# A change to a kernel

A Trainium2 kernel in Tile for eight cores. Each change is traced through the code before it is run; then its result is given, and at the end why.

## The inputs

From the reference program:

~~~python
kernel_name = 'mk_vit_tower_d2_tok_img512_r4_e273f9'
~~~

The reference program's inputs, by name, type and shape, before any split over the cores:

~~~text
x: bfloat16 [128, 2, 104, 104]
L0_tok_gamma: bfloat16 [10, 104, 104]
L0_tok_beta: bfloat16 [10, 104, 104]
L0_tok_W: bfloat16 [128, 10, 8, 8]
L0_tok_b: bfloat16 [128]
L0_attn_positions: bfloat16 [256, 128]
L0_attn_scales: bfloat16 [256]
L0_attn_values: bfloat16 [256, 128]
L0_attn_W_out: bfloat16 [128, 128]
L0_attn_b_out: bfloat16 [128]
L0_ffn_weight: bfloat16 [128, 128]
L1_ffn_router_w: bfloat16 [64, 128]
L1_ffn_bias: bfloat16 [64]
L1_ffn_shared_w_gate: bfloat16 [2, 64, 128]
L1_ffn_shared_w_up: bfloat16 [2, 64, 128]
L1_ffn_shared_w_down: bfloat16 [2, 128, 64]
L1_ffn_w_gate: bfloat16 [64, 64, 128]
L1_ffn_w_up: bfloat16 [64, 64, 128]
L1_ffn_w_down: bfloat16 [64, 128, 64]
~~~

## The kernel

This version passes the check below.

~~~python
import numpy as np
import concourse.bass as bass
from concourse import mybir
FP = mybir.dt.float32
BF = mybir.dt.bfloat16
HF = mybir.dt.float16
FR = mybir.dt.float32r
AL = mybir.AluOpType
AF = mybir.ActivationFunctionType
AX = mybir.AxisListType
NB = 16
NP = 169
T = NB * NP
U = 338
NU = T // U
TT = 114
TO = (0, 112, 224)
E = 64
CAP = 4056.0
GRP = [list(range(8))]
GU = 128
LP = NB * 2 * 1352 + 2 * GU
def input_shard_spec():
    return {"x": (("core_a", "core_b", "hbm"), None, None, None)}
def kernel(tc, ins, outs):
    nc = tc.nc
    out = outs[0]
    V, S, G, PE, SY = nc.vector, nc.scalar, nc.gpsimd, nc.tensor, nc.sync
    outf = out[:, :, :].rearrange("b t d -> (b t) d")
    mask_np = np.ones((80, 117), np.float32)
    for s in range(5):
        for dy in range(8):
            m = np.ones(117, np.float32)
            if s in (1, 2) and dy >= 4:
                m[12] = 0
            if s in (3, 4) and dy < 4:
                m[0] = 0
            if s in (1, 3):
                m[13:17] = 0
            if s in (2, 4):
                m[113:] = 0
            for cc in range(2):
                mask_np[s * 16 + cc * 8 + dy] = m
    ind_np = np.zeros((128, 3, 16), np.float32)
    for p in range(128):
        b, q = p // 8, p % 4
        ind_np[p, 0, b] = 1
        ind_np[p, 1, b] = float(q == 0)
        ind_np[p, 2, b] = float(q == 3)
    utr_np = (np.arange(338)[None, :] >= np.arange(TT)[:, None]).astype(np.float32)
    tri_np = np.zeros((8, 64, 8), np.float32)
    for k in range(8):
        tri_np[k, :, :k] = 1
    vv = np.ones(128) / np.sqrt(128.0)
    cen = np.eye(128) - np.outer(vv, vv)
    w_ = vv.copy()
    w_[127] -= 1.0
    rot = (np.eye(128) - 2.0 * np.outer(w_, w_) / (w_ @ w_)) @ cen
    rot[127, :] = 0
    rot_d = nc.inline_tensor(np.ascontiguousarray(rot.T).astype(np.float32), name="rot_d")
    row_np = np.zeros((1, 512), np.float32)
    row_np[0, 127] = 1
    row_np[0, 128:255] = 1
    row_np[0, 256:] = 1
    row_d = nc.inline_tensor(row_np.astype(mybir.dt.np(HF)), name="row_d")
    ident_d = nc.inline_tensor(np.eye(128, dtype=np.float32), name="ident_d")
    mask_d = nc.inline_tensor(mask_np.astype(mybir.dt.np(BF)), name="mask_d")
    ind_d = nc.inline_tensor(ind_np.reshape(128, 48), name="ind_d")
    utr_d = nc.inline_tensor(utr_np.astype(mybir.dt.np(BF)), name="utr_d")
    tri_d = nc.inline_tensor(tri_np, name="tri_d")
    scr = nc.dram_tensor("scr", (8, LP), BF)
    gbs = nc.dram_tensor("gbs", (2, 8, 13520), BF)
    gates_d = nc.dram_tensor("gates_d", (E, T), BF)
    SC = float(1.0 / np.sqrt(512.0))
    x = ins["x"]
    with tc.sbuf_pool(name="cst", bufs=1) as C:
        man = {mybir.EngineType.PE, mybir.EngineType.Activation, mybir.EngineType.DVE, mybir.EngineType.Pool}
        pro = tc.manual_schedule()
        pro.__enter__()
        zt = C.tile([8, GU], BF, name="zt")
        V.memset(zt[:], 0.0)
        natp = tc.sbuf_pool(name="nt", bufs=2, side="right")
        NT = natp.__enter__()
        xs2 = NT.tile([128, 2, 26, 104], BF, name="xs2", tag="nat")
        SY.dma_start(out=xs2[:, 0], in_=x[:, :, :, :].rearrange("b c (q y) x -> (b c q) y x", q=4))
        SY.dma_start(out=scr[:, GU:LP - GU].rearrange("d (r x) -> d r x", x=104),
                     in_=x[:, :, :, :].rearrange("b c (py dy) x -> dy (b c py) x", dy=8))
        identf = C.tile([128, 128], FP, name="identf")
        identb = C.tile([128, 128], BF, name="identb")
        identh = C.tile([128, 128], HF, name="identh")
        cmat = C.tile([128, 128], FR, name="cmat")
        S.dma_start(out=scr[:, 0:GU], in_=zt[:])
        S.dma_start(out=scr[:, LP - GU:], in_=zt[:])
        S.dma_start(out=identf[:], in_=ident_d[:, :])
        for k, nm_ in enumerate(("L0_tok_gamma", "L0_tok_beta")):
            G.dma_start(out=gbs[k].rearrange("d (r x) -> d r x", x=104), in_=ins[nm_][:, :, :].rearrange("c (py dy) x -> dy (c py) x", dy=8))
        onesm = C.tile([128, 128], BF, name="onesm")
        V.memset(onesm[:], 1.0 / 128)
        onesf = C.tile([128, 128], FP, name="onesf")
        V.memset(onesf[:], 1.0)
        onesm1 = C.tile([1, 128], BF, name="onesm1")
        V.memset(onesm1[:], 1.0)
        eps5 = C.tile([128, 1], FP, name="eps5")
        V.memset(eps5[:], 1e-5)
        lsc = C.tile([128, 1], FP, name="lsc")
        V.memset(lsc[:], float(0.5 * np.log(SC)))
        c01 = C.tile([128, 1], FP, name="c01")
        V.memset(c01[:], 0.1)
        e7 = C.tile([128, 1], FP, name="e7")
        V.memset(e7[:], 1e-7)
        VW = C.tile([128, 2, 128], HF, name="VW")
        VWc = C.tile([128, 2, 128], HF, name="VWc")
        wq = C.tile([128, 128], BF, name="wq")
        wcs = C.tile([128, 1], FP, name="wcs")
        rwT = C.tile([128, 64], BF, name="rwT")
        rb = C.tile([128, 64], BF, name="rb")
        WG = C.tile([128, 33, 128], BF, name="WG")
        WU = C.tile([128, 33, 128], BF, name="WU")
        WD = C.tile([128, 33, 128], BF, name="WD")
        h = C.tile([128, T], FR, name="h")
        hf = h[:].bitcast(FP)
        x2 = C.tile([128, T], FP, name="x2")
        x4 = C.tile([128, T], HF, name="x4")
        triT = C.tile([64, 8], FP, name="triT")
        am = C.tile([128, NU], FP, name="am")
        ga = C.tile([128, 4], FP, name="ga")
        utr = C.tile([TT, 338], BF, name="utr")
        psum = tc.psum_pool(name="ps", bufs=2)
        PS = psum.__enter__()
        def pmid(n):
            return PS.tile([128, 512], FP, name=n, tag="b", bufs=4)
        def ppc(n):
            return PS.tile([128, 512], FP, name=n, tag="pc", bufs=3)
        def schedule(gens, order, n=None):
            for g_ in gens:
                next(g_)
            for d in order[:n]:
                next(gens[int(d, 36)], None)
            assert n or all(next(g_, None) is None for g_ in gens)
        work = tc.sbuf_pool(name="wk", bufs=4)
        W = work.__enter__()
        def layernorm(sl, n, cm, bias=0.0):
            yield
            pc = ppc("pc")
            PE.matmul(pc[:, 0:n], cm[:], h[:, sl], start=True, stop=True)
            rs_ = yield from variance(pc, n, bias=bias)
            return pc, rs_
        def variance(pc, n, par=False, bias=0.0):
            yield
            sq = W.tile([128, U], HF, name="sq")
            S.activation(sq[:, 0:n], pc[:, 0:n], AF.Square)
            yield
            pv = PS.tile([128, 512], FP, name="pv", tag="v", bufs=1)
            rs_ = W.tile([128, U], FP, name="rs_")
            PE.matmul(pv[:, 0:n], onesm[:], sq[:, 0:n], start=True, stop=True)
            yield
            S.activation(rs_[:, 0:n], pv[:, 0:n], AF.Ln, bias=eps5[:])
            yield
            S.activation(rs_[:, 0:n], rs_[:, 0:n], AF.Exp, scale=-0.5, bias=bias)
            return rs_
        wap = tc.sbuf_pool(name="wa", bufs=3)
        WA = wap.__enter__()
        cvp = tc.sbuf_pool(name="cv", bufs=1)
        P = cvp.__enter__()
        wn = P.tile([128, 640], BF, name="wn")
        S.dma_start(out=wn[:], in_=ins["L0_tok_W"][:, :, :, :].rearrange("e c a b -> e (c a b)"))
        ind = P.tile([128, 3, 16], FP, name="ind")
        S.dma_start(out=ind[:], in_=ind_d[:, :].rearrange("p (a b) -> p a b", a=3))
        mk = P.tile([80, 1352], BF, name="mk")
        mkt = P.tile([80, 117], BF, name="mkt")
        S.dma_start(out=mkt[:], in_=mask_d[:, :])
        cmr = P.tile([128, 128], FR, name="cmr")
        cmr32 = P.tile([128, 128], FP, name="cmr32")
        S.dma_start(out=cmr32[:], in_=rot_d[:, :])
        pn = P.tile([128, 2, 128], BF, name="pn")
        S.dma_start(out=pn[:], in_=ins["L0_attn_positions"][:, :].rearrange("(a p) d -> p a d", p=128))
        S.preload_act_table_set("natural_log_exp_and_others")
        bcol = P.tile([128, 1], BF, name="bcol")
        row = P.tile([1, 512], HF, name="row")
        gam = P.tile([80, 1352], BF, name="gam")
        bet = P.tile([80, 1352], BF, name="bet")
        xgb = [P.tile([128, 2, 1352], HF, name=f"xgb{i}") for i in range(4)]
        x1b = [P.tile([128, U], HF, name=f"x1b{i}") for i in range(3)]
        wT = P.tile([128, 8, 128], BF, name="wT")
        V.memset(wT[:], 0.0)
        for i in range(4):
            V.memset(xgb[i][64:128], 0.0)
        for i in range(3):
            V.memset(x1b[i][:], 1.0)
        xt = P.tile([80, NB, 1352], BF, name="xt")
        sv = scr[:, :]
        def load_xt(b0, nb, q, lo=0, hi=18):
            k = 0
            for s, (ysh, xsh) in enumerate(((0, 0), (4, -4), (4, 4), (-4, -4), (-4, 4))):
                for cc in range(2):
                    for dyd, nd in (((0, 8),) if s == 0 else ((0, 4), (4, 4))):
                        ysrc = dyd + ysh
                        base = GU + (ysrc // 8) * 104 + xsh + cc * 1352 + b0 * 2704
                        a = bass.AP(tensor=sv.tensor, offset=(ysrc % 8) * LP + base, ap=[[LP, nd], [2704, nb], [1, 1352]])
                        p0 = s * 16 + cc * 8 + dyd
                        if lo <= k < hi:
                            q.dma_start(out=xt[p0:p0 + nd, b0:b0 + nb], in_=a)
                        k += 1
        load_xt(0, 4, SY, 0, 12)
        vn = P.tile([128, 2, 128], BF, name="vn")
        SY.dma_start(out=vn[:], in_=ins["L0_attn_values"][:, :].rearrange("(a p) d -> p a d", p=128))
        won = P.tile([128, 128], BF, name="won")
        SY.dma_start(out=won[:], in_=ins["L0_attn_W_out"][:, :])
        load_xt(0, 4, G, 12, 15)
        G.tensor_copy(identb[:], identf[:])
        G.tensor_copy(identh[:], identf[:])
        load_xt(0, 4, G, 15, 18)
        for k, t_ in enumerate((gam, bet)):
            G.dma_start(out=t_[:], in_=bass.AP(tensor=gbs[:, :, :].tensor, offset=k * 108160, ap=[[1352, 10], [13520, 8], [1, 1352]]))
        posT = P.tile([128, 256], HF, name="posT")
        onesq = P.tile([128, 256], HF, name="onesq")
        vT_ = P.tile([128, 384], BF, name="vT_")
        wnv = wn[:].rearrange("e (k dx) -> e k dx", dx=8)
        pw = PS.tile([128, 1024], BF, name="pw", tag="b", bufs=4)
        for dx in range(8):
            PE.transpose(pw[0:80, dx * 128:dx * 128 + 128], wnv[:, :, dx], identb[:])
        bo = P.tile([1, 128], BF, name="bo")
        SY.dma_start(out=bo[:], in_=ins["L0_attn_b_out"][:].rearrange("(o d) -> o d", o=1))
        sc1 = P.tile([128, 256], BF, name="sc1")
        SY.dma_start(out=sc1[:], in_=ins["L0_attn_scales"][:].rearrange("(o d) -> o d", o=1).to_broadcast([128, 256]))
        load_xt(4, 4, SY)
        load_xt(8, 8, SY)
        pid = SY.partition_id()
        SY.dma_start(out=triT[:], in_=tri_d[bass.ds(pid, 1), :, :].rearrange("o p f -> (o p) f"))
        SY.dma_start(out=utr[:], in_=utr_d[:, :])
        wf = P.tile([128, 128], BF, name="wf")
        SY.dma_start(out=wf[:], in_=ins["L0_ffn_weight"][:, :])
        rwn = P.tile([64, 128], BF, name="rwn")
        SY.dma_start(out=rwn[:], in_=ins["L1_ffn_router_w"][:, :])
        SY.dma_start(out=rb[:], in_=ins["L1_ffn_bias"][:].rearrange("(o d) -> o d", o=1).to_broadcast([128, 64]))
        st = P.tile([128, 2, 9], FP, name="st")
        xjunk = NT.tile([128, 26, 104], BF, name="xjunk", tag="nat")
        S.activation(xs2[:, 1], xs2[:, 0], AF.Square, accum_out=st[:, 1, 0:1])
        S.activation(xjunk[:], xs2[:, 0], AF.Copy, accum_out=st[:, 0, 0:1])
        S.copy(wT[0:80].rearrange("p a b -> p (a b)"), pw[0:80, :])
        pt = PS.tile([128, 1024], BF, name="ptp", tag="b", bufs=4)
        for a in range(2):
            PE.transpose(pt[:, a * 128:a * 128 + 128], pn[:, a, :], identb[:])
        p32 = P.tile([128, 256], FP, name="p32")
        S.activation(p32[:], pt[:, 0:256], AF.Copy, scale=-2.0)
        p2 = P.tile([128, 256], FP, name="p2")
        G.tensor_tensor(out=p2[:], in0=p32[:], in1=p32[:], op=AL.mult)
        G.dma_start(out=bcol[:], in_=ins["L0_tok_b"][:].rearrange("(p o) -> p o", o=1))
        G.dma_start(out=row[:], in_=row_d[:, :])
        G.tensor_copy(cmr[:], cmr32[:])
        G.tensor_scalar(out=cmat[:], in0=identf[:], scalar1=-1.0 / 128, scalar2=None, op0=AL.add)
        def red(i, ysl, xsl):
            V.tensor_reduce(out=st[:, :, i:i + 1], in_=xs2[:, :, ysl, xsl], axis=AX.XY, op=AL.add)
        a4, z4, al = slice(0, 4), slice(100, 104), slice(0, 104)
        y0, y1, ya = slice(0, 4), slice(22, 26), slice(0, 26)
        mid = slice(4, 100)
        red(1, ya, a4)
        red(2, ya, z4)
        red(3, y0, mid)
        red(4, y1, mid)
        red(5, y0, a4)
        red(6, y0, z4)
        red(7, y1, a4)
        red(8, y1, z4)
        st2 = P.tile([128, 2, 4], FP, name="st2")
        rs = P.tile([128, 2, 16], FP, name="rs")
        def s_(i):
            return st[:, :, i:i + 1]
        V.tensor_tensor(out=st2[:, :, 0:1], in0=s_(1), in1=s_(2), op=AL.add)
        V.tensor_scalar(out=st2[:, :, 1:2], in0=s_(0), scalar1=5.0, scalar2=None, op0=AL.mult)
        V.scalar_tensor_tensor(out=st2[:, :, 0:1], in0=st2[:, :, 0:1], scalar=-2.0, in1=st2[:, :, 1:2], op0=AL.mult, op1=AL.add)
        V.tensor_tensor(out=s_(5), in0=s_(5), in1=s_(6), op=AL.add)
        V.scalar_tensor_tensor(out=st2[:, :, 1:2], in0=s_(3), scalar=-2.0, in1=s_(5), op0=AL.mult, op1=AL.subtract)
        V.tensor_tensor(out=s_(7), in0=s_(7), in1=s_(8), op=AL.add)
        V.scalar_tensor_tensor(out=st2[:, :, 2:3], in0=s_(4), scalar=-2.0, in1=s_(7), op0=AL.mult, op1=AL.subtract)
        for k in range(2):
            V.tensor_scalar(out=rs[:, k, :], in0=ind[:, 0, :], scalar1=st2[:, k, 0:1], scalar2=None, op0=AL.mult)
            V.scalar_tensor_tensor(out=rs[:, k, :], in0=ind[:, 1, :], scalar=st2[:, k, 1:2], in1=rs[:, k, :], op0=AL.mult, op1=AL.add)
            V.scalar_tensor_tensor(out=rs[:, k, :], in0=ind[:, 2, :], scalar=st2[:, k, 2:3], in1=rs[:, k, :], op0=AL.mult, op1=AL.add)
        V.tensor_tensor(out=mk[:].rearrange("p (a b) -> p a b", a=13), in0=mkt[:, 0:13, None].to_broadcast([80, 13, 104]), in1=mkt[:, None, 13:117].to_broadcast([80, 13, 104]), op=AL.mult)
        pst = pmid("pst")
        PE.matmul(pst[:, 0:32], onesf[:], rs[:].rearrange("p a b -> p (a b)"), start=True, stop=True)
        gm = mk
        V.tensor_tensor(out=gm[:], in0=gam[:], in1=mk[:], op=AL.mult)
        mom = P.tile([128, 2, 16], FP, name="mom")
        V.tensor_scalar(out=mom[:].rearrange("p a b -> p (a b)"), in0=pst[:, 0:32], scalar1=1.0 / 108160, scalar2=None, op0=AL.mult)
        nm = P.tile([128, 16], FP, name="nm")
        rst = P.tile([128, 16], FP, name="rst")
        V.tensor_scalar(out=nm[:], in0=mom[:, 0, :], scalar1=-1.0, scalar2=None, op0=AL.mult)
        V.tensor_tensor(out=rst[:], in0=nm[:], in1=nm[:], op=AL.mult)
        V.tensor_tensor(out=rst[:], in0=mom[:, 1, :], in1=rst[:], op=AL.subtract)
        S.activation(rst[:], rst[:], AF.Ln, bias=e7[:])
        S.activation(rst[:], rst[:], AF.Exp, scale=-0.5)
        pp = ppc("pp")
        PE.matmul(pp[0:1, 0:256], onesf[:, 0:1], p2[:], start=True, stop=True)
        pq = pmid("pq")
        PE.matmul(pq[:, 0:256], cmr32[:], p32[:], start=True, stop=False)
        prow = P.tile([1, 256], FP, name="prow")
        S.activation(prow[:], pp[0:1, 0:256], AF.Copy, scale=0.25)
        hi = P.tile([1, 256], HF, name="hi")
        S.copy(hi[:], prow[:])
        lo = P.tile([1, 256], HF, name="lo")
        G.tensor_tensor(out=lo[:], in0=prow[:], in1=hi[:], op=AL.subtract)
        gv = gam[:].rearrange("p (py x) -> p py x", x=104)
        bv = bet[:].rearrange("p (py x) -> p py x", x=104)
        Wg = P.tile([128, NP], FP, name="Wg")
        Wb = P.tile([128, NP], FP, name="Wb")
        pgb = pmid("pgb")
        for dx in range(8):
            PE.matmul(pgb[:, 0:169], wT[0:80, dx, :], gv[:, :, dx::8], start=dx == 0, stop=dx == 7)
        pgb2 = pmid("pgb2")
        for dx in range(8):
            PE.matmul(pgb2[:, 0:169], wT[0:80, dx, :], bv[:, :, dx::8], start=dx == 0, stop=dx == 7)
        def mul_image(b, e_, k=None):
            c = slice(0, 1352) if k is None else slice(k * 676, k * 676 + 676)
            e_.tensor_tensor(out=xgb[b // 2 % 4][0:80, b % 2, c], in0=xt[:, b, c], in1=gm[:, c], op=AL.mult)
        nmr = P.tile([128, 16], FP, name="nmr")
        V.tensor_tensor(out=nmr[:], in0=nm[:], in1=rst[:], op=AL.mult)
        mul_image(0, V)
        mul_image(1, V)
        bf32 = P.tile([128, 1], FP, name="bf32")
        V.tensor_copy(bf32[:], bcol[:])
        V.tensor_copy(Wg[:], pgb[:, 0:169])
        V.tensor_scalar(out=Wb[:], in0=pgb2[:, 0:169], scalar1=bf32[:, 0:1], scalar2=None, op0=AL.add)
        mul_image(2, V)
        mul_image(3, V)
        wts = (("L1_ffn_w_gate", "L1_ffn_shared_w_gate", WG), ("L1_ffn_w_up", "L1_ffn_shared_w_up", WU), ("L1_ffn_w_down", "L1_ffn_shared_w_down", WD))
        nats = {}
        def load_weights(k):
            nm_, sh_, W_ = wts[k]
            nat = NT.tile([128, 33, 128], BF, name="nat", tag="nat")
            if W_ is WD:
                SY.dma_start(out=nat[:, 0:32, :].rearrange("p j (e f) -> p (j e) f", e=2), in_=ins[nm_][:, :, :].rearrange("e d f -> d e f"))
                SY.dma_start(out=nat[:, 32, :].rearrange("p (e f) -> p e f", e=2), in_=ins[sh_][:, :, :].rearrange("e d f -> d e f"))
            else:
                SY.dma_start(out=nat[:, 0:32, :], in_=ins[nm_][:, :, :].rearrange("(j e) f d -> (e f) j d", e=2))
                SY.dma_start(out=nat[:, 32, :], in_=ins[sh_][:, :, :].rearrange("e f d -> (e f) d"))
            nats[k] = nat
        load_weights(0)
        load_weights(1)
        pro.__exit__(None, None, None)
        def prep():
            yield
            PE.matmul(pq[:, 0:256], row[:, 0:128], hi[:], start=False, stop=True)
            yield
            S.copy(posT[:], pq[:, 0:256])
            yield
            pq2 = pmid("pq2")
            PE.matmul(pq2[:, 0:256], row[:, 0:128], lo[:], start=True, stop=False)
            PE.matmul(pq2[:, 0:256], row[:, 128:256], row[:, 256:512], start=False, stop=True)
            yield
            S.copy(onesq[:], pq2[:, 0:256])
            yield
            pt = PS.tile([128, 1024], BF, name="ptw", tag="b", bufs=4)
            for a in range(2):
                PE.transpose(pt[:, a * 128:a * 128 + 128], vn[:, a, :], identb[:])
            PE.transpose(pt[:, 256:384], won[:], identb[:])
            yield
            S.copy(vT_[:], pt[:, 0:384])
            for a in range(2):
                yield
                pv = pmid("pvw")
                PE.matmul(pv[:, 0:128], vT_[:, a * 128:a * 128 + 128], vT_[:, 256:384], start=True, stop=False)
                PE.matmul(pv[:, 0:128], onesm1[:], bo[:], start=False, stop=True)
                yield
                S.copy(VW[:, a, :], pv[:, 0:128])
                yield
                vmean = P.tile([128, 1], FP, name=f"vmean{a}")
                V.tensor_reduce(out=vmean[:], in_=VW[:, a, :], axis=AX.X, op=AL.add)
                V.tensor_scalar(out=vmean[:], in0=vmean[:], scalar1=-1.0 / 128, scalar2=None, op0=AL.mult)
                V.tensor_scalar(out=VWc[:, a, :], in0=VW[:, a, :], scalar1=vmean[:, 0:1], scalar2=None, op0=AL.add)
        def prep_ffn():
            yield
            wam = P.tile([128, 1], FP, name="wam")
            V.tensor_reduce(out=wam[:], in_=wf[:], axis=AX.X, op=AL.max, apply_absolute_value=True)
            yield
            pa = pmid("pa2")
            PE.transpose(pa[0:1, 0:128], wam[:], identf[:])
            yield
            am1 = P.tile([1, 1], FP, name="am1")
            V.tensor_reduce(out=am1[:], in_=pa[0:1, 0:128], axis=AX.X, op=AL.max)
            V.tensor_scalar(out=am1[:], in0=am1[:], scalar1=1e-12, scalar2=None, op0=AL.max)
            yield
            pb = pmid("pb2")
            PE.matmul(pb[:, 0:1], onesf[0:1, :], am1[:], start=True, stop=True)
            yield
            wsr = P.tile([128, 2], FP, name="wsr")
            V.tensor_copy(wsr[:, 0:1], pb[:, 0:1])
            V.reciprocal(wsr[:, 1:2], wsr[:, 0:1])
            ws = P.tile([128, 1], FP, name="ws")
            V.tensor_scalar(out=ws[:], in0=wsr[:, 1:2], scalar1=448.0, scalar2=None, op0=AL.mult)
            V.tensor_scalar(out=wcs[:], in0=wsr[:, 0:1], scalar1=1.0 / 448.0, scalar2=None, op0=AL.mult)
            yield
            quant(nc, P, wq[:], wf[:], ws[:, 0:1], [128, 128], "w")
            yield
            pr = PS.tile([128, 1024], BF, name="pr", tag="b", bufs=4)
            PE.transpose(pr[:, 0:64], rwn[:], identb[0:64, 0:64])
            yield
            V.tensor_copy(rwT[:], pr[:, 0:64])
        offs = {}
        def pool_images():
            for u in range(NU):
                if u == 2:
                    yield
                if u == 4:
                    yield
                yield
                off = WA.tile([128, U], FP, name="off")
                for k in range(2):
                    b = u * 2 + k
                    G.tensor_scalar(out=off[:, k * 169:k * 169 + 169], in0=Wg[:], scalar1=nmr[:, b:b + 1], scalar2=1.0, op0=AL.mult, op1=AL.mult)
                G.tensor_tensor(out=off[:].rearrange("p (k n) -> p k n", k=2), in0=off[:].rearrange("p (k n) -> p k n", k=2), in1=Wb[:, None, :].to_broadcast([128, 2, 169]), op=AL.add)
                offs[u] = off
                if u >= 2 and u % 2 == 0:
                    for k in range(2):
                        yield
                        mul_image(2 * u + 1, G, k)
        def phase_a(u):
            sl = slice(u * U, (u + 1) * U)
            if u >= 2:
                if u >= 4:
                    yield
                for k in range(1 + u % 2):
                    yield
                    mul_image(2 * u + k, V)
            yield
            xv = xgb[u % 4][:].rearrange("p b (py x) -> p (b py) x", x=104)
            pcv = pmid("pcv")
            for dx in range(8):
                PE.matmul(pcv[:, 0:U], wT[:, dx, :], xv[:, :, dx::8], start=dx == 0, stop=dx == 7)
            yield
            for k in range(2):
                b = u * 2 + k
                V.scalar_tensor_tensor(out=h[:, b * 169:b * 169 + 169], in0=pcv[:, k * 169:k * 169 + 169], scalar=rst[:, b:b + 1], in1=offs[u][:, k * 169:k * 169 + 169], op0=AL.mult, op1=AL.add)
            pc, rs_ = yield from layernorm(sl, U, cmr)
            yield
            x1 = x1b[u % 3]
            V.tensor_tensor(out=x1[0:127], in0=pc[0:127, 0:U], in1=rs_[0:127], op=AL.mult)
            yield
            x1q = WA.tile([128, U], HF, name="x1q")
            G.tensor_tensor(out=x1q[:], in0=x1[:], in1=x1[:], op=AL.mult)
            yield
            pds = [pmid("pd0"), pmid("pd1")]
            dd = WA.tile([TT, 768], FP, name="dd", bufs=4)
            for k in range(3):
                o = pds[k // 2][0:TT, (k % 2) * 256:(k % 2) * 256 + 256]
                PE.matmul(o, x1[:, TO[k]:TO[k] + TT], posT[:], start=True, stop=False)
                PE.matmul(o, x1q[:, TO[k]:TO[k] + TT], onesq[:], start=False, stop=True)
            yield
            V.tensor_scalar(out=dd[:, 0:512], in0=pds[0][0:TT, :], scalar1=1e-18, scalar2=None, op0=AL.max)
            V.tensor_scalar(out=dd[:, 512:768], in0=pds[1][0:TT, 0:256], scalar1=1e-18, scalar2=None, op0=AL.max)
            yield
            S.activation(dd[:], dd[:], AF.Ln)
            yield
            S.activation(dd[:], dd[:], AF.Exp, scale=0.5)
            yield
            S.activation(dd[:], dd[:], AF.Ln, bias=c01[0:TT])
            yield
            S.activation(dd[:], dd[:], AF.Exp, scale=-1.0)
            yield
            mx = WA.tile([TT, 3], FP, name="mx")
            sm = WA.tile([TT, 3], FP, name="sm")
            for k in range(3):
                ks = slice(k * 256, k * 256 + 256)
                V.tensor_tensor_reduce(out=dd[:, ks], in0=dd[:, ks], in1=sc1[0:TT], scale=1.0, scalar=-3.0e38, op0=AL.mult, op1=AL.max, accum_out=mx[:, k:k + 1])
            yield
            V.tensor_scalar(out=mx[:], in0=mx[:], scalar1=-1.0, scalar2=None, op0=AL.mult)
            yield
            ee = WA.tile([TT, 768], HF, name="ee")
            for k in range(3):
                ks = slice(k * 256, k * 256 + 256)
                S.activation(ee[:, ks], dd[:, ks], AF.Exp, bias=mx[:, k:k + 1], accum_out=sm[:, k:k + 1])
            yield
            V.reciprocal(sm[:], sm[:])
            yield
            for k in range(3):
                ks = slice(k * 256, k * 256 + 256)
                G.tensor_scalar(out=ee[:, ks], in0=ee[:, ks], scalar1=sm[:, k:k + 1], scalar2=1.0, op0=AL.mult, op1=AL.mult)
            yield
            aT = WA.tile([128, 2, U], HF, name="aT")
            pt = PS.tile([128, 2, 512], HF, name="pt2", tag="b", bufs=4)
            for k in range(3):
                for a in range(2):
                    PE.transpose(pt[:, a, TO[k]:TO[k] + TT], ee[:, k * 256 + a * 128:k * 256 + a * 128 + 128], identh[0:TT, 0:TT])
            yield
            pc = ppc("pc")
            PE.matmul(pc[:, 0:U], cmat[:], h[:, sl], start=True, stop=False)
            yield
            V.tensor_copy(aT[:], pt[:, :, 0:U])
            yield
            for a in range(2):
                PE.matmul(pc[:, 0:U], VWc[:, a, :], aT[:, a, :], start=False, stop=a == 1)
            po = pmid("po0")
            for a in range(2):
                PE.matmul(po[:, 0:U], VW[:, a, :], aT[:, a, :], start=a == 0, stop=a == 1)
            yield
            V.tensor_tensor(out=h[:, sl], in0=hf[:, sl], in1=po[:, 0:U], op=AL.add)
            rs_ = yield from variance(pc, U, True)
            yield
            V.tensor_tensor(out=x2[:, sl], in0=pc[:, 0:U], in1=rs_[:], op=AL.mult)
            yield
            V.tensor_reduce(out=am[:, u:u + 1], in_=x2[:, sl], axis=AX.X, op=AL.max, apply_absolute_value=True)
        def background():
            for k in range(3):
                W_ = wts[k][2]
                for j0 in range(0, 33, 8):
                    n = min(8, 33 - j0)
                    yield
                    nat = nats[k]
                    pt = PS.tile([128, 1024], BF, name="pte", tag="b", bufs=4)
                    for j in range(n):
                        PE.transpose(pt[:, j * 128:j * 128 + 128], nat[:, j0 + j, :], identb[:])
                    ev = (k * 5 + j0 // 8) % 2
                    yield
                    if j0 == 32 and W_ is WD:
                        (V.tensor_scalar_mul if ev else S.mul)(W_[:, 32, :], pt[:, 0:128], 0.5)
                    else:
                        (V.tensor_copy if ev else S.copy)(W_[:, j0:j0 + n, :].rearrange("p a b -> p (a b)"), pt[:, 0:n * 128])
        with tc.manual_schedule(engines=man):
            schedule([phase_a(u) for u in range(2)] + [prep()] + [phase_a(u) for u in range(2, NU)] + [pool_images(), prep_ffn()],
                ('9222229990022122231900001110144100011221000066110867999349993933315544384003335715669900011445533466'
                 '55566311448553300045a114453aaaaa59977466611533847748aa0770004431105331156677730080448688678678871117'
                 '5551333568173338444477738433555837844458777766687446688554476665587766555768888776657888676688888'))
            ax1 = P.tile([128, 1], FP, name="ax1")
            V.tensor_reduce(out=ax1[:], in_=am[:], axis=AX.X, op=AL.max)
            ev = P.tile([128, 8, 1], FP, name="ev")
            with tc.collective(replica_groups=GRP, shared_outs=[ev[:]], sems=1) as cc:
                (recv,) = cc.sems
                cc.remote_dma_broadcast_einops(ev[:], ax1[:], remote_sem=recv, repeat="R p f -> S p R f")
                cc.wait_inc(recv, 16, acquire=[ev[:]])
            bg = background()
            for _ in range(12):
                next(bg)
            load_weights(2)
            for _ in range(2):
                next(bg)
            amc = P.tile([128, 1], FP, name="amc")
            V.tensor_reduce(out=amc[:], in_=ev[:].rearrange("p a b -> p (a b)"), axis=AX.X, op=AL.max)
            pa = pmid("pa3")
            PE.transpose(pa[0:1, 0:128], amc[:], identf[:])
            g1 = P.tile([1, 1], FP, name="g1")
            V.tensor_reduce(out=g1[:], in_=pa[0:1, 0:128], axis=AX.X, op=AL.max)
            V.tensor_scalar(out=g1[:], in0=g1[:], scalar1=1e-12, scalar2=None, op0=AL.max)
            pb = pmid("pb3")
            PE.matmul(pb[:, 0:1], onesf[0:1, :], g1[:], start=True, stop=True)
            V.tensor_copy(ga[:, 0:1], pb[:, 0:1])
            V.reciprocal(ga[:, 1:2], ga[:, 0:1])
            V.tensor_scalar(out=ga[:, 2:3], in0=ga[:, 1:2], scalar1=448.0, scalar2=None, op0=AL.mult)
            V.tensor_scalar(out=ga[:, 3:4], in0=ga[:, 0:1], scalar1=wcs[:, 0:1], scalar2=1.0 / 448.0, op0=AL.mult, op1=AL.mult)
        cvp.__exit__(None, None, None)
        wap.__exit__(None, None, None)
        rtp = tc.sbuf_pool(name="rt", bufs=1, reuse_waits="tile")
        R = rtp.__enter__()
        huq = tc.sbuf_pool(name="hq", bufs=4, reuse_waits="tile")
        HQ = huq.__enter__()
        wbp = tc.sbuf_pool(name="wb", bufs=3, reuse_waits="tile")
        WB = wbp.__enter__()
        vT = R.tile([64, T], BF, name="vT")
        rk = R.tile([64, T], FP, name="rk")
        def phase_b(u):
            sl = slice(u * U, (u + 1) * U)
            hs = h[:, sl]
            hsf = hf[:, sl]
            yield
            xs = WB.tile([128, U], FP, name="xs")
            V.tensor_scalar(out=xs[:], in0=x2[:, sl], scalar1=ga[:, 2:3], scalar2=None, op0=AL.mult)
            xq = WB.tile([128, U], BF, name="xq")
            q_ = e4m3(nc, WB, xq[:], xs, [128, U], "x")
            for d_ in (0.42, 0.42, 0.25):
                yield
                next(q_)
            yield
            po = pmid("pof")
            PE.matmul(po[:, 0:U], wq[:], xq[:], start=True, stop=True)
            yield
            V.scalar_tensor_tensor(out=hs, in0=po[:, 0:U], scalar=ga[:, 3:4], in1=hsf, op0=AL.mult, op1=AL.add)
            pc, rs_ = yield from layernorm(sl, U, cmat, lsc[:])
            yield
            x3 = x3s[u]
            G.memset(x3[:, U:U + 4], 0.0)
            V.tensor_tensor(out=x3[:, 0:U], in0=pc[:, 0:U], in1=rs_[:], op=AL.mult)
            yield
            pc = ppc("pc")
            for b in range(2):
                PE.matmul(pc[:, b * 169:b * 169 + 169], cmat[:], h[:, u * U + b * 169:u * U + b * 169 + 169], start=b == 0, stop=False, skip_group_check=True)
            for b in range(2):
                if b:
                    yield
                for r in range(2):
                    PE.matmul(pc[:, b * 169:b * 169 + 169], xtks[u][:, b, r, :], ets[u][:, b, r, 0:169], start=False, stop=r == 1, skip_group_check=True)
            rs_ = yield from variance(pc, U)
            yield
            x4f = WB.tile([128, U], FP, name="x4f")
            V.tensor_tensor(out=x4f[:], in0=pc[:, 0:U], in1=rs_[:], op=AL.mult)
            yield
            G.tensor_copy(x4[:, sl], x4f[:])
            yield
            xlo = WB.tile([128, U], HF, name="xlo")
            G.tensor_tensor(out=xlo[:], in0=x4f[:], in1=x4[:, sl], op=AL.subtract)
            yield
            pl = pmid("pl")
            lgt = WB.tile([TT, 3, 64], FP, name="lgt")
            for k in range(3):
                PE.matmul(pl[0:TT, k * 64:k * 64 + 64], x4[:, u * U + TO[k]:u * U + TO[k] + TT], rwT[:], start=True, stop=False)
                PE.matmul(pl[0:TT, k * 64:k * 64 + 64], xlo[:, TO[k]:TO[k] + TT], rwT[:], start=False, stop=True)
            yield
            m8 = WB.tile([TT, 3, 8], FP, name="m8", bufs=8)
            V.tensor_tensor(out=lgt[:], in0=pl[0:TT, 0:192].rearrange("p (a b) -> p a b", a=3), in1=rb[0:TT, None, :].to_broadcast([TT, 3, 64]), op=AL.add)
            yield
            for k in range(3):
                V.max(m8[:, k, :], lgt[:, k, :])
            msk = WB.tile([TT, 3, 64], BF, name="msk", bufs=8)
            eg = WB.tile([TT, 6, 64], FP, name="eg", bufs=8)
            gn = WB.tile([TT, 3, 64], BF, name="gn", bufs=8)
            s6 = WB.tile([TT, 6], FP, name="s6", bufs=8)
            yield
            G.tensor_tensor(out=eg[:, 3:6], in0=lgt[:], in1=m8[:, :, 0:1].to_broadcast([TT, 3, 64]), op=AL.subtract)
            yield
            V.tensor_tensor(out=msk[:], in0=lgt[:], in1=m8[:, :, 5:6].to_broadcast([TT, 3, 64]), op=AL.is_ge)
            yield
            prk = pmid("prk")
            PE.matmul(prk[0:64, 0:U], msk[0:112, 0], utr[0:112, 0:U], start=True, stop=False)
            PE.matmul(prk[0:64, 112:U], msk[0:112, 1], utr[0:112, 0:U - 112], start=False, stop=False)
            PE.matmul(prk[0:64, 224:U], msk[:, 2], utr[:, 0:U - 224], start=False, stop=True)
            yield
            S.activation(eg[:, 0:3], eg[:, 3:6], AF.Exp)
            nexp.append(u)
            if len(nexp) == NU:
                S.preload_act_table_set("silu_and_others")
            yield
            G.tensor_tensor(out=eg[:, 3:6], in0=eg[:, 0:3], in1=msk[:], op=AL.mult)
            yield
            if u:
                S.activation(rk[:, sl], prk[0:64, 0:U], AF.Identity, bias=rk[:, u * U - 1:u * U])
            else:
                S.copy(rk[:, sl], prk[0:64, 0:U])
            yield
            V.tensor_reduce(out=s6[:], in_=eg[:], axis=AX.X, op=AL.add)
            yield
            V.scalar_tensor_tensor(out=s6[:, 3:6], in0=s6[:, 0:3], scalar=1e-9, in1=s6[:, 3:6], op0=AL.mult, op1=AL.add)
            yield
            V.reciprocal(s6[:, 3:6], s6[:, 3:6])
            yield
            G.tensor_tensor(out=gn[:], in0=eg[:, 3:6], in1=s6[:, 3:6].rearrange("p (a b) -> p a b", b=1).to_broadcast([TT, 3, 64]), op=AL.mult)
            yield
            pt = PS.tile([128, 1024], BF, name="plT", tag="b", bufs=4)
            for k in range(3):
                PE.transpose(pt[0:64, TO[k]:TO[k] + TT], gn[:, k], identb[0:TT, 0:TT])
            yield
            S.copy(vT[:, sl], pt[0:64, 0:U])
        nexp = []
        x3s = [WB.tile([128, U + 4], HF, name="x3", bufs=NU) for u in range(NU)]
        ens = [WB.tile([86, 2, 2, 172], HF, name="en", bufs=NU) for u in range(NU)]
        xtks = [WB.tile([86, 2, 2, 128], HF, name="xtk", bufs=NU) for u in range(NU)]
        ets = [WB.tile([86, 2, 2, 170], HF, name="et", bufs=NU) for u in range(NU)]
        def image(u, b):
            x3, en, xtk, et = x3s[u], ens[u][:, b], xtks[u][:, b], ets[u][:, b]
            yield
            pss = pmid("ps0")
            for k in range(2):
                o = b * 169 + k * 86
                PE.matmul(pss[0:86, k * 169:k * 169 + 169], x3[:, o:o + 86], x3[:, b * 169:b * 169 + 169], start=True, stop=True, skip_group_check=True)
            yield
            nm2 = WB.tile([86, 2], FP, name="nm2", bufs=16)
            V.tensor_reduce(out=nm2[:], in_=pss[0:86, 0:338].rearrange("p (k n) -> p k n", k=2), axis=AX.X, op=AL.max, negate=True)
            yield
            rsum = WB.tile([86, 2], FP, name="rsum", bufs=16)
            for k in range(2):
                S.activation(en[:, k, 0:169], pss[0:86, k * 169:k * 169 + 169], AF.Exp, bias=nm2[:, k:k + 1], accum_out=rsum[:, k:k + 1])
            yield
            V.reciprocal(rsum[:], rsum[:])
            yield
            G.memset(en[:, :, 169:172], 0.0)
            for k in range(2):
                G.tensor_scalar(out=en[:, k, 0:169], in0=en[:, k, 0:169], scalar1=rsum[:, k:k + 1], scalar2=1.0, op0=AL.mult, op1=AL.mult)
            yield
            ptk = PS.tile([128, 1024], HF, name="ptk", tag="b", bufs=4)
            for k in range(2):
                PE.transpose(ptk[0:86, k * 128:k * 128 + 128], x3[:, b * 169 + k * 86:b * 169 + k * 86 + 86], identh[:])
            yield
            pet = PS.tile([128, 1024], HF, name="pet", tag="b", bufs=4)
            for k, nn in ((0, 86), (1, 83)):
                for r in range(2):
                    PE.transpose(pet[0:86, r * 512 + k * 86:r * 512 + k * 86 + nn], en[0:nn, k, r * 86:r * 86 + 86], identh[0:nn, 0:nn])
            yield
            S.activation(xtk.rearrange("p a b -> p (a b)"), ptk[0:86, 0:256], AF.Copy, scale=float(SC ** -0.5))
            yield
            S.copy(et[:, :, 0:169], pet[0:86, :].rearrange("p (r n) -> p r n", r=2)[:, :, 0:169])
            if b:
                yield
                po = pmid("po1")
                for b_ in range(2):
                    for r in range(2):
                        PE.matmul(po[:, b_ * 169:b_ * 169 + 169], xtks[u][:, b_, r, :], ets[u][:, b_, r, 0:169], start=r == 0, stop=r == 1, skip_group_check=True)
                yield
                sl = slice(u * U, (u + 1) * U)
                V.tensor_tensor(out=h[:, sl], in0=hf[:, sl], in1=po[:, 0:U], op=AL.add)
        gens_b = [phase_b(u) for u in range(NU)] + [image(u, b) for u in range(NU) for b in range(2)] + [bg]
        rest = ('0102o0oo1o200111000000323225111142223533089411222333488555993334784488888995999915ba57244dcbbaaddcc4'
                 '47773eeefff000cccaa7ccaaacaeeeee4ebbbbb666fffffdd666bf555oddddooo4hhhggg9900566iii1b66b116jjj0oooogg'
                 'gggghhhhh11000771oh6kkklll2d22jj11333ojjjiii777kkjdkiikkiklllll227mml1111nnmmm22224hh44oonnn33000055'
                 '5jj3334403mmmm22221444nnn666000fn555377766n7f1423335550410506661177n22036774344475555233166176766712'
                 '3344455541667776256531777l1125333322226l000555577777766666444444')
        with tc.manual_schedule(engines=man):
            schedule(gens_b, rest, 425)
        cnt = R.tile([128, 1], FP, name="cnt")
        ev2 = R.tile([128, 8, 1], FP, name="ev2")
        pre = R.tile([64, 8], FP, name="pre")
        thr = R.tile([64, 1], FP, name="thr")
        def counts():
            V.memset(cnt[:], 0.0)
            V.tensor_copy(cnt[0:64, :], rk[:, T - 1:T])
            with tc.collective(replica_groups=GRP, shared_outs=[ev2[:]], sems=1) as cc:
                (recv,) = cc.sems
                cc.remote_dma_broadcast_einops(ev2[:], cnt[:], remote_sem=recv, repeat="R p f -> S p R f")
                cc.wait_inc(recv, 16, acquire=[ev2[:]])
        def thresholds():
            V.tensor_tensor(out=pre[:], in0=ev2[0:64].rearrange("p a b -> p (a b)"), in1=triT[:], op=AL.mult)
            V.tensor_reduce(out=thr[:], in_=pre[:], axis=AX.X, op=AL.add)
            V.tensor_scalar(out=thr[:], in0=thr[:], scalar1=-1.0, scalar2=CAP, op0=AL.mult, op1=AL.add)
        gT = R.tile([64, T], BF, name="gT")
        chunks, c0 = [], 0
        for n in (400, 512, 512, 512, 512, 256):
            chunks.append((c0, n))
            c0 += n
        def gates(c):
            c0, n = chunks[c]
            V.scalar_tensor_tensor(out=gT[:, c0:c0 + n], in0=rk[:, c0:c0 + n], scalar=thr[:, 0:1], in1=vT[:, c0:c0 + n], op0=AL.is_le, op1=AL.mult)
            SY.dma_start(out=gates_d[:, c0:c0 + n], in_=gT[:, c0:c0 + n])
        order = [32] + list(range(32))
        items = [(c, q) for c in range(len(chunks)) for q in range(33)]
        NI = len(items)
        LAG = 17
        gd = gates_d[:, :]
        st_ = {}
        gbt = {}
        pos = {}
        todo = []
        def up(i):
            c, q = items[i]
            c0, n = chunks[c]
            j = order[q]
            ph = ppc("ph")
            pu = pmid("pu")
            PE.matmul(ph[:, 0:n], WG[:, j, :], x4[:, c0:c0 + n], start=True, stop=True)
            PE.matmul(pu[:, 0:n], WU[:, j, :], x4[:, c0:c0 + n], start=True, stop=True)
            sg = HQ.tile([128, 512], BF, name="sg", bufs=3)
            S.activation(sg[:, 0:n], ph[:, 0:n], AF.Silu)
            if i % (3 if i < LAG else 4) == 1:
                us = HQ.tile([128, 512], BF, name="us", bufs=2)
                S.copy(us[:, 0:n], pu[:, 0:n])
                st_[i] = (sg, us, n)
            else:
                st_[i] = (sg, pu, n)
        def mul(i):
            sg, u_, n = st_[i]
            hu = HQ.tile([128, 512], BF, name="hu", bufs=LAG + 5)
            V.tensor_tensor(out=hu[:, 0:n], in0=sg[:, 0:n], in1=u_[:, 0:n], op=AL.mult)
            st_[i] = hu
        with tc.manual_schedule():
            counts()
            i0 = 0
            def start():
                at[0] += 1
                i = at[0]
                up(i)
                if i:
                    mul(i - 1)
            at = [-1]
            done = [rest[:425].count("01234567"[u]) for u in range(NU)]
            for k, d in enumerate(rest[425:]):
                if k % 6 == 2:
                    start()
                g_ = int(d, 36)
                if g_ < NU:
                    done[g_] += 1
                    if done[g_] > 34:
                        continue
                next(gens_b[g_], None)
            for u in range(NU):
                start()
                next(gens_b[u], None)
                next(gens_b[u], None)
                if u == 5:
                    thresholds()
                    gates(0)
            i0 = at[0] + 1
            assert all(next(g_, None) is None for g_ in gens_b)
        wbp.__exit__(None, None, None)
        natp.__exit__(None, None, None)
        with tc.sbuf_pool(name="ew", bufs=4, reuse_waits="tile") as P:
            def load_gates(c, q):
                c0, n = chunks[c]
                gb8 = P.tile([128, 4, 512], BF, name="gb", bufs=8)
                j = order[q]
                for e in range(2):
                    SY.dma_start(out=gb8[e * 64:e * 64 + 64, :, 0:n], in_=bass.AP(tensor=gd.tensor, offset=(2 * j + e) * T + c0, ap=[[0, 64], [2 * T, 4], [1, n]]))
                gbt[c, j // 4] = gb8
            def gate(i):
                c, q = items[i]
                n = chunks[c][1]
                j = order[q]
                hu = st_[i]
                if j < 32:
                    gb = gbt[c, j // 4][:, j % 4, :]
                    hg = P.tile([128, 512], BF, name="hg", bufs=8)
                    (G if i % 2 else V).tensor_tensor(out=hg[:, 0:n], in0=hu[:, 0:n], in1=gb[:, 0:n], op=AL.mult)
                    st_[i] = hg
            def down(i, slot):
                c, q = items[i]
                c0, n = chunks[c]
                if q == 0:
                    pos[c] = PS.tile([128, 512], FP, name="po", tag="v", bufs=1)
                po = pos[c]
                PE.matmul(po[:, 0:n], WD[:, order[q], :], st_[i][:, 0:n], start=q == 0, stop=q == 32)
                if q < 32:
                    return
                m = n // 4
                fT = P.tile([128, 512], BF, name="fT", bufs=2)
                V.tensor_tensor(out=fT[:, 0:n], in0=hf[:, c0:c0 + n], in1=po[:, 0:n], op=AL.add)
                mine = P.tile([m, 512], BF, name=f"mine{m}", bufs=2)
                ev = P.tile([m, 8, 512], BF, name=f"evo{m}", bufs=3 if m == 128 else 1)
                def tail1():
                    pt = PS.tile([128, 1024], BF, name="pt", tag="b", bufs=4)
                    for k in range(4):
                        PE.transpose(pt[0:m, k * 128:k * 128 + 128], fT[:, k:n:4], identb[:])
                    S.copy(mine[:], pt[0:m, 0:512])
                def tail2():
                    with tc.collective(replica_groups=GRP, shared_outs=[ev[:]], sems=1) as cc:
                        (recv,) = cc.sems
                        cc.remote_dma_broadcast_einops(ev[:], mine[:], remote_sem=recv, repeat="R p f -> S p R f")
                        cc.wait_inc(recv, 16, acquire=[ev[:]])
                def tail3():
                    ov = outf.rearrange("(r t) d -> r t d", r=8)[:, c0:c0 + n, :].rearrange("r (p k) d -> p r (k d)", k=4)
                    SY.dma_start(out=ov, in_=ev[:])
                todo.extend([(slot + 2, tail1), (slot + 4, tail2), (slot + 14, tail3)])
            with tc.manual_schedule():
                loads = [(c, q) for c in range(len(chunks)) for q in range(1, 33, 4)]
                nl, gt, dn, nc_ = 0, 0, 0, 1
                hold = 0
                for i in range(i0, NI + LAG + 30):
                    while nc_ < len(chunks) and i >= 33 * nc_ - 18:
                        gates(nc_)
                        nc_ += 1
                    while nl < len(loads) and loads[nl][0] * 33 + loads[nl][1] <= i + 18 and loads[nl][0] < nc_:
                        load_gates(*loads[nl])
                        nl += 1
                    if i < NI:
                        up(i)
                    tgt = min(i - 2, NI - 1) if i >= NI else min(i - 2, int((i - LAG) * 1.2))
                    if 0 <= i - 1 < NI:
                        mul(i - 1)
                    k = 0
                    while gt <= tgt and (gt == 0 or k < 3):
                        gate(gt)
                        gt += 1
                        k += 1
                    while (dn < gt - 3 or (i >= NI and dn < gt)) and i >= hold:
                        down(dn, i)
                        dn += 1
                        if dn % 33 == 0:
                            hold = i + 2
                    for e in [e for e in todo if e[0] <= i]:
                        e[1]()
                        todo.remove(e)
                assert dn == NI and not todo
        huq.__exit__(None, None, None)
        rtp.__exit__(None, None, None)
        work.__exit__(None, None, None)
        psum.__exit__(None, None, None)
def quant(nc, P, dst, src, sc, shape, tag):
    xs = P.tile(shape, FP, name="qx" + tag)
    nc.vector.tensor_scalar(out=xs[:], in0=src, scalar1=sc, scalar2=448.0, op0=AL.mult, op1=AL.min)
    for _ in e4m3(nc, P, dst, xs, shape, tag):
        pass
def e4m3(nc, P, dst, xs, shape, tag):
    V = nc.vector
    K = float(2 ** 20 + 1)
    Mg = float(1.5 * 2 ** 14)
    d = P.tile(shape, FP, name="qd" + tag)
    V.scalar_tensor_tensor(out=d[:], in0=xs[:], scalar=K, in1=xs[:], op0=AL.mult, op1=AL.subtract)
    yield
    V.scalar_tensor_tensor(out=d[:], in0=xs[:], scalar=K, in1=d[:], op0=AL.mult, op1=AL.subtract)
    yield
    V.tensor_scalar(out=dst, in0=d[:], scalar1=Mg, scalar2=Mg, op0=AL.add, op1=AL.subtract)
    yield
~~~

## The check

Each version is built for the chip and then run in the instruction-level simulator with its race detector on. The run must end, and the outputs must be finite and agree with the reference within bounds. A version can fail by a data race, a semaphore race, a deadlock, NaN or inf, wrong values, a read of memory that it has not written, or a refusal by the build. The simulator fills memory that was never written with NaN and refuses most reads of bytes that still belong to an earlier tile. Tile gives a tile its slot at its first write; tiles of one tag take their slots in the order in which the code first writes them, while other ready work may be reordered; a deadlock over slots is found when the kernel is built.

## Change 1, to the kernel above

~~~diff
--- before.py
+++ after.py
@@ -769,7 +769,7 @@
             at = [-1]
             done = [rest[:425].count("01234567"[u]) for u in range(NU)]
             for k, d in enumerate(rest[425:]):
-                if k % 6 == 2:
+                if k % 8 == 2:
                     start()
                 g_ = int(d, 36)
                 if g_ < NU:
@@ -781,7 +781,9 @@
                 start()
                 next(gens_b[u], None)
                 next(gens_b[u], None)
-                if u == 5:
+                if u in (2, 4):
+                    start()
+                if u == 3:
                     thresholds()
                     gates(0)
             i0 = at[0] + 1
~~~

### Trace

1. The diff, hunk by hunk.
   - Hunk 1: `if k % 6 == 2` becomes `k % 8 == 2`. This moves `start()` calls among the `rest[425:]` steps. Touched: `ph` (tag "pc", 3 slots), `pu` (tag "b", 4 slots), `sg` (3), `us` (2), `hu` (22).
   - Hunk 2: adds `if u in (2, 4): start()` after the two `next` calls, touching the same tags. `thresholds(); gates(0)` moves from u == 5 to u == 3, touching `ev2`, `thr`, `rk`, `vT`, `gT`, `gates_d`.

2. How many starts now? `rest` has four lines of 100 characters and one of 64, so 464, and `rest[425:]` is the 39 characters `l1125333322226l000555577777766666444444`. Before, k = 2, 8, 14, 20, 26, 32, 38 gave 7 starts, and the u loop 8, total 15. Now k = 2, 10, 18, 26, 34 give 5, the u loop 8, and the extras 2, total 15. So `i0 = at[0] + 1` is 15 both times. The main loop starts at the same `i` with nothing skipped or repeated, and `mul` has run for 0..13, using 14 of 22 `hu` slots.

3. Which columns does each early `up` read? Items 0..14 are all in chunk 0, so `x4[:, 0:400]` spans units 0 and 1. The first start is still at k = 2, and later starts read the same columns. `counts()` precedes the loop and reads `rk[:, T-1:T]`, which unit 7 writes with a bias chained through all earlier units; each unit writes `x4` well before its `rk`. The operand is therefore written before any start.

4. Can the "b" ring lock up in the 39 steps? The leading `l` is image(6, 1): nine of its eleven segments precede index 425, so k = 0 emits `po1` and k = 14 the add into `h` that frees it. Before, pu0, pu1 and pu2 came within that span, four live tiles at most. Now pu0 (k = 2) and pu1 (k = 10) come within it, and pu2 only at k = 18. The ring is looser. The last two segments of each phase are held back by `done[g_] > 34`, and the `prk` tiles are already read since unit 7's `rk` is done.

5. Can the extra starts lock it up? The u loop numbers are u0:5, u1:6, u2:7, extra 8, u3:9, u4:10, extra 11, u5:12, u6:13, u7:14. Around u = 2 the "b" tiles run pu6, plT1, pu7, plT2, pu8, pu9, plT3, pu10, plT4. If each slot is taken as reused four tiles later, pu9 needs plT1's copy, plT3 needs pu7's `S.copy` into `us` (7 % 3 == 1), pu10 needs plT2's copy, and plT4 needs `mul(8)`, which is issued right after `up(9)`. Around u = 4, pu10 likewise goes through `us`. Every needed reader is ahead in program order.

6. The other rings: `ph` is read by its Silu at once. `sg` for item i needs `mul(i-3)`, issued in the start of i-2. `us` items 7 and 10 are consumed by `mul` before 13 reuses a slot. None waits on a later instruction.

7. Does `gates(0)` at u == 3 read unwritten `vT`? It reads `vT[:, 0:400]`, units 0 and 1. Their `S.copy(vT[:, sl], ...)` is the second `next` at u = 0 and u = 1, ahead of u == 3. `rk` columns 0..399 are also ready, and Tile orders VectorE behind ScalarE. `thr` is written by `thresholds()` just before, and `triT` in the prologue.

8. Does the earlier wait on `ev2` close a cycle between cores? `counts()` still issues the send and `wait_inc(recv, 16, acquire=[ev2[:]])` before any of these starts, from `cnt`, which needs only `rk`. VectorE may stall at u = 3, with `mul(9)` and later ones behind it, and TensorE may fill its slots meanwhile. The peers' sends do not depend on those. No cycle, and no semaphore use is altered.

9. `gates(0)` writes `gT` columns and `gates_d[:, 0:400]` once. `load_gates` follows in the main loop, and `nc_` still starts at 1, so later chunks keep their places. ScalarE runs only Copy and Silu here: the Exp calls precede `preload_act_table_set("silu_and_others")`, which precedes `rk` of unit 7; the Trainium skill says cheap functions such as copy are in every set.

10. Weighing: the diff redistributes 15 starts without altering their number, values or reads. The riskiest new access is `vT[:, 0:400]` at u == 3, closed by unit 1's `S.copy` into `vT` two trips earlier. No fault was found, so a pass is forecast.

Verdict before the run: it passes the check (chance of passing: 95 in 100).

### Result

The version passed the check.

## Why change 1 passed

A near version read memory that it had not written, or went out of bounds:

~~~text
concourse.bass_interp.WorkerFailure: Worker process crashed during simulation: 1 (exit code 1), 2 (exit code 1), 3 (exit code 1), 4 (exit code 1), 6 (exit code 1), 7 (exit code 1), 8 (exit code 1)
Worker 1 raised RuntimeError: Attempt to read data for sbuf tensor vT_1200 (id: 183) accessed memory that's potentially conflicting with
- off_584 (line 408, id: 104)
(The other workers' errors are in this exception's `raised`, and on stderr.)
~~~

From that version to this one:

~~~diff
--- before.py
+++ after.py
@@ -782,5 +782,7 @@
                 next(gens_b[u], None)
                 next(gens_b[u], None)
-                if u == 0:
+                if u in (2, 4):
+                    start()
+                if u == 3:
                     thresholds()
                     gates(0)
~~~

The likeliest place to break was the moved `gates(0)`. Its `scalar_tensor_tensor` reads `vT[:, c0:c0 + n]` with `chunks[0] = (0, 400)`: all 338 columns of unit 0 and the first 62 of unit 1. The line that writes them is `S.copy(vT[:, sl], pt[0:64, 0:U])`, the last of 36 segments of `phase_b`. `done[g_] > 34` holds the last two segments back for the final loop's two `next` calls, so unit 1's copy exists in the program only once trip u == 1 has passed.

The near version had `if u == 0:`. Columns 338 to 399 of `vT` were then still unwritten in program order, and Tile can make a read wait only for a write that precedes it. The pool of `off` had been closed and its bytes reused, which fits "Attempt to read data for sbuf tensor vT_1200 ... potentially conflicting with - off_584". The message names the tensors but not the reading instruction. In the code only `gates` reads `vT`, and its calls for later chunks come in the main loop, after every copy, so the read is the one in `gates(0)`. The two extra starts that also differ do not touch `vT`. At u == 3 units 0 to 3 are copied, so the read is covered.

The deciding rule, from the code and the message: a read must follow, in the order the code emits, the write of every column it takes. The 15 starts, 5 + 8 + 2, leave `i0` at 15.

The trace in hindsight. The forecast was right. Step 7 decided it: it took `vT[:, 0:400]` as units 0 and 1, and found both copies ahead of u == 3, the line the near version breaks. The recount agrees: 39 characters remain from index 425 on, starts were 7 + 8 and are 5 + 8 + 2, `phase_b` has 36 segments, and plT4 comes four tiles after pu8. The pass settles the doubts about the "b" ring in steps 4 and 5 and about the earlier read of `ev2` in step 8, for the simulator; a chip was not run.

To carry over. When a chunked consumer is moved earlier among generator steps, convert its column range into producer units and check that the last unit's write is emitted first: a 400-column chunk over 338-column units needs two.
